# A change to a kernel

A Trainium2 kernel in Tile. Each change is traced through the code before it is run; then its result is given, and at the end why.

## The inputs

The reference program's inputs, by name, type and shape:

~~~text
x: float32 [8, 128, 64, 64]
L0_conv_off_w: float32 [27, 128, 3, 3]
L0_conv_off_b: float32 [27]
L0_conv_w: float32 [128, 128, 3, 3]
L0_conv_b: float32 [128]
L0_conv_gamma: float32 [128]
L0_conv_beta: float32 [128]
L1_conv_gate_w: float32 [4, 128]
L1_conv_gate_b: float32 [4]
L1_conv_gate_bias: float32 [4]
L1_conv_expert_w: float32 [4, 128, 128, 3, 3]
L1_conv_expert_b: float32 [4, 128]
L1_conv_shared_w: float32 [128, 128, 3, 3]
L1_conv_shared_b: float32 [128]
~~~

## The kernel

This version passes the check below. Parts that the changes do not touch are left out, as marked.

~~~python
from contextlib import ExitStack
import concourse.bass as bass
import concourse.tile as tile
from concourse import mybir
from concourse._compat import with_exitstack
from concourse.masks import make_identity
F32 = mybir.dt.float32
I32 = mybir.dt.int32
AF = mybir.ActivationFunctionType
ALU = mybir.AluOpType
AX = mybir.AxisListType
PSUM = bass.MemoryType.PSUM
DRAM = bass.MemoryType.DRAM
P = 128
H = W = 64
HW = H * W
HP = WP = H + 2
TAPS = 9
NT = HW // P
CH = 512
NCH = HW // CH
TPC = CH // P
TH = NT // 2
NQ = HP * WP // P
TQ = 4
MARGIN = WP + 1
NE = 4
TOPK = 2
GN_EPS = 1e-5
BN_EPS = 1e-5
REACH = 2
NR = 2 * REACH + 1
T = 6
Q = T + 2 * REACH
QQ = Q * Q
NT1 = (H + 2) // T
WB = W + 2
ROWPAD = REACH + 1
NQI = H + 2 * ROWPAD
YSTEP = TAPS * WB
XSTEP = TAPS * T
GROW = NR * YSTEP
HROW = NT1 * NR * XSTEP
LATER = 4
WP6 = W + 2 * ROWPAD
# ... lines 46 to 64 left out
):
    nc = tc.nc
    B = x.shape[0]
    const = ctx.enter_context(tc.tile_pool(name="const", bufs=1))
    small = ctx.enter_context(tc.tile_pool(name="small", bufs=2))
    dram = ctx.enter_context(tc.tile_pool(name="dram", bufs=1, space=DRAM))
    ps_s = ctx.enter_context(tc.tile_pool(name="ps_s", bufs=1, space=PSUM))
    gsel = const.tile([P, 32, 4], F32, name="gsel")
# ... lines 73 to 82 left out
    nhalf = const.tile([P, 1], F32, name="nhalf")
    nc.gpsimd.memset(nhalf, -0.5)
    db_sb = const.tile([P, 1], F32, name="db_sb")
    gamma_sb = const.tile([P, 1], F32, name="gamma_sb")
    beta_sb = const.tile([P, 1], F32, name="beta_sb")
    ydram = [dram.tile([P, HW], F32, name=f"yd{b}") for b in range(B)]
    ymv = const.tile([P, 2], F32, name="ymv")
    def rsqrt(dst, var, eps):
        ve = small.tile([P, 1], F32, name="ve")
        nc.vector.tensor_scalar(ve, var, eps, None, ALU.add)
        nc.gpsimd.tensor_tensor(dst, ve, nhalf, ALU.pow)
    def group_affine(stats, scale=None, shift=None):
        mv = small.tile([P, 2], F32, name="mv")
        nc.vector.bn_aggr(mv, stats)
        pm = ps_s.tile([P, 4], F32, name="pm", tag="pss")
        nc.tensor.matmul(pm[:, 0:1], lhsT=gsel, rhs=mv[:, 0:1], start=True, stop=True)
        d = small.tile([P, 1], F32, name="d")
        nc.vector.tensor_tensor(d, mv[:, 0:1], pm[:, 0:1], ALU.subtract)
        e = small.tile([P, 1], F32, name="e")
        nc.vector.scalar_tensor_tensor(e, d, d, mv[:, 1:2], ALU.mult, ALU.add)
        pv = ps_s.tile([P, 4], F32, name="pv", tag="pss")
        nc.tensor.matmul(pv[:, 0:1], lhsT=gsel, rhs=e, start=True, stop=True)
        gm = small.tile([P, 1], F32, name="gm")
        nc.vector.tensor_tensor(gm, mv[:, 0:1], d, ALU.subtract)
        if scale is None:
            scale = small.tile([P, 1], F32, name="scale")
            shift = small.tile([P, 1], F32, name="shift")
        rsqrt(scale, pv[:, 0:1], GN_EPS)
        nc.vector.scalar_tensor_tensor(shift, gm, -1.0, scale, ALU.mult, ALU.mult)
        pooled = small.tile([P, 1], F32, name="pooled")
        nc.vector.tensor_tensor(pooled, d, scale, ALU.mult)
        return scale, shift, pooled
    def clear_border(t):
        nc.gpsimd.memset(t[:, 0, :], 0.0)
        nc.gpsimd.memset(t[:, HP - 1, :], 0.0)
        nc.gpsimd.memset(t[:, 1 : HP - 1, 0:1], 0.0)
        nc.gpsimd.memset(t[:, 1 : HP - 1, WP - 1 : WP], 0.0)
    def padded(pool, name):
        t = pool.tile([P, HP, WP], F32, name=name)
        clear_border(t)
        return t
    rowwise = [dram.tile([27, HW], F32, name=f"rowwise{b}") for b in range(B)]
    colwise = [dram.tile([TAPS, W, H], F32, name=f"colwise{b}") for b in range(B)]
    tables_of = [[dram.tile([NQI * max(GROW, HROW)], F32, name=f"tab{a}{i}") for i in range(2)] for a in "yx"]
    y_table, x_table = ([t[b % 2] for b in range(B)] for t in tables_of)
    steps = const.tile([P, NR], F32, name="steps")
    for r in range(NR):
        nc.gpsimd.memset(steps[:, r : r + 1], float(REACH - r))
    ones_r = const.tile([P, 1], F32, name="ones_r")
    nc.gpsimd.memset(ones_r, 0.0)
    for j in range(4):
        nc.gpsimd.memset(ones_r[32 * j : 32 * j + 18], 1.0)
    most = const.tile([P, B], F32, name="most")
    pads = [const.tile([P, NQI, W], F32, name=f"pad{i}") for i in range(2)]
    count_i = const.tile([1, 1], I32, name="count_i")
    def dense():
        with ExitStack() as st:
            st.enter_context(tc.manual_schedule())
            a1 = st.enter_context(tc.tile_pool(name="d1", bufs=1))
            a2 = st.enter_context(tc.tile_pool(name="d2", bufs=2))
            a3 = st.enter_context(tc.tile_pool(name="d3", bufs=2))
            a6 = st.enter_context(tc.tile_pool(name="d6", bufs=5))
            ps_c = st.enter_context(tc.tile_pool(name="ps_c", bufs=2, space=PSUM))
            ps_q = st.enter_context(tc.tile_pool(name="ps_q", bufs=3, space=PSUM))
            ps_y = st.enter_context(tc.tile_pool(name="ps_y", bufs=1, space=PSUM))
            ps_t = st.enter_context(tc.tile_pool(name="ps_t", bufs=1, space=PSUM))
            picked = [a1.tile([P, NT1, Q, Q], F32, name=f"picked{i}") for i in range(2)]
            for t in pads:
                nc.gpsimd.memset(t[:, 0:ROWPAD], 0.0)
                nc.gpsimd.memset(t[:, ROWPAD + H :], 0.0)
            for t in picked:
                nc.gpsimd.memset(t[:, 0, :, 0:ROWPAD], 0.0)
                nc.gpsimd.memset(t[:, NT1 - 1, :, Q - ROWPAD :], 0.0)
            offw_sb = a1.tile([P, TAPS, 32], F32, name="offw_sb")
            nc.gpsimd.memset(offw_sb[:, :, 27:32], 0.0)
            offu_sb = [a1.tile([P, 3, 32], F32, name=f"offu_sb{i}") for i in range(2)]
            offb_sb = a1.tile([P, 1], F32, name="offb_sb")
            nc.gpsimd.memset(offb_sb, 0.0)
            ident = a1.tile([P, P], F32, name="ident")
            nc.gpsimd.memset(ident, 1.0)
# ... lines 163 to 166 left out
            combos = [a1.tile([P, H // 2, W], F32, name=f"combo{i}") for i in range(2)]
            flat = combos[1].rearrange("p h w -> p (h w)")
            off_y, mask = (
                flat[0:WB, i * YSTEP : (i + 1) * YSTEP].rearrange(
                    "p (u v j) -> p u v j", u=3, v=3
                )
                for i in range(2)
            )
            off_x = flat[0:WB, 2 * YSTEP : 2 * YSTEP + TAPS * (WP6 - 1) + ROWPAD]
            x_wts = [a1.tile([P, NT1, T, TAPS, T], F32, name=f"xwts{i}") for i in range(3)]
            y_wts = [a1.tile([P, T, TAPS, WB], F32, name=f"ywts{i}") for i in range(2)]
            for t in (y_wts[0], x_wts[0]):
                nc.gpsimd.memset(t, 0.0)
            samples = [a1.tile([P, TAPS, T + 2, WB], F32, name=f"samples{i}") for i in range(2)]
            dw_sb = a1.tile([P, TAPS, P], F32, name="dw_sb")
            ystats = a1.tile([P, B, NT1, 6], F32, name="ystats")
            ymvs = a1.tile([P, B, 2], F32, name="ymvs")
            xts, ss = {}, {}
            bands = [(b, j) for b in range(B) for j in range(NT1)]
            def tables(b):
                def pause(n):
                    for _ in range(n):
                        yield
                if b == B:
                    return
                pad = pads[b % 2]
                others = (nc.sync, nc.sync) if b else (nc.scalar, nc.gpsimd)
                for q in range(4):
                    rows = slice(16 * q, 16 * q + 16)
                    nc.sync.dma_start(
                        out=pad[:, ROWPAD + 16 * q : ROWPAD + 16 * q + 16],
                        in_=x[b].rearrange("c (h w) -> c h w", w=W)[:, rows],
                    )
                    yield from pause(5)
                yield from pause(3)
                stats = small.tile([P, NCH, 6], F32, name="stats")
                part = [
                    pad[:, ROWPAD + 8 * c : ROWPAD + 8 * c + 8].rearrange("p h w -> p (h w)")
                    for c in range(NCH)
                ]
# ... lines 207 to 209 left out
                mv = small.tile([P, 2], F32, name="mv")
                nc.vector.bn_aggr(mv, stats)
                yield from pause(3)
                pm = ps_s.tile([P, 4], F32, name="pm", tag="pss")
                nc.tensor.matmul(pm[:, 0:1], lhsT=gsel, rhs=mv[:, 0:1], start=True, stop=True)
                yield from pause(3)
                d = small.tile([P, 1], F32, name="d")
                nc.vector.tensor_tensor(d, mv[:, 0:1], pm[:, 0:1], ALU.subtract)
                ev = small.tile([P, 1], F32, name="e")
                nc.vector.scalar_tensor_tensor(ev, d, d, mv[:, 1:2], ALU.mult, ALU.add)
                gm = small.tile([P, 1], F32, name="gm")
                nc.vector.tensor_tensor(gm, mv[:, 0:1], d, ALU.subtract)
                yield from pause(2)
                pv = ps_s.tile([P, 4], F32, name="pv", tag="pss")
                nc.tensor.matmul(pv[:, 0:1], lhsT=gsel, rhs=ev, start=True, stop=True)
                yield from pause(3)
                ve = small.tile([P, 1], F32, name="ve")
                nc.vector.tensor_scalar(ve, pv[:, 0:1], GN_EPS, None, ALU.add)
                yield from pause(2)
                scale = small.tile([P, 1], F32, name="scale")
                nc.gpsimd.tensor_tensor(scale, ve, nhalf, ALU.pow)
                yield from pause(3)
                shift = small.tile([P, 1], F32, name="shift")
                nc.vector.scalar_tensor_tensor(shift, gm, -1.0, scale, ALU.mult, ALU.mult)
                yield
                for c in range(0, NCH, 2):
                    nc.scalar.activation(part[c], part[c], AF.Identity, bias=shift, scale=scale)
                    nc.vector.tensor_scalar(
                        part[c + 1], part[c + 1], scale, shift, ALU.mult, ALU.add
                    )
                    yield
                yield from pause(2)
                om = a1.tile([P, 2, HW // 4], F32, name="om", tag="om")
# ... lines 243 to 246 left out
                def combine(j):
# ... lines 248 to 251 left out
                    for half in range(2):
                        rows = [
                            pad[:, ROWPAD - 1 + H // 2 * half + i :][:, 0 : H // 2 : 2]
                            for i in (lo, hi)
# ... lines 256 to 262 left out
                weight_of = {
                    0: offw_sb[:, 0:3], 1: offu_sb[0], 2: offu_sb[1], 3: offw_sb[:, 6:9]
                }
                pcs = {}
                def tap(j, kx):
                    if kx == 1:
                        pcs[j] = ps_c.tile([P, CH], F32, name="pc")
                    lo, hi = max(0, 1 - kx), min(W, W + 1 - kx)
                    for q in range(4):
                        nc.tensor.matmul(
                            pcs[j][32 * q : 32 * q + 32].rearrange("p (h w) -> p h w", w=W)[
                                :, :, lo:hi
                            ],
                            lhsT=weight_of[j][:, kx],
                            rhs=combo_of[j][:, 8 * q : 8 * q + 8, lo + kx - 1 : hi + kx - 1],
                            start=(kx == 1), stop=(kx == 2),
                            skip_group_check=True,
                        )
                def taken(j):
                    return pcs.pop(j).rearrange("p (t w) -> p t w", w=W)
                for j in (1, 2):
                    yield from combine(j)
# ... lines 285 to 290 left out
                yield from pause(3)
                nc.scalar.activation(even, taken(1), AF.Identity, bias=offb_sb)
                yield from combine(0)
                yield
# ... lines 295 to 314 left out
                yield
                nc.scalar.copy(omc, omr.rearrange("p (h w) -> p w h", w=W))
                yield from pause(4)
                for j in range(4):
                    nc.sync.dma_start(
                        out=rowwise[b][:, j * HW // 4 : (j + 1) * HW // 4],
                        in_=omr[32 * j : 32 * j + 27],
# ... lines 322 to 326 left out
                nc.vector.tensor_reduce(
                    most[:, b : b + 1], omr, AX.X, ALU.max, apply_absolute_value=True
                )
                if b == 0:
                    for t in (y_wts[1], x_wts[1], x_wts[2]):
                        nc.vector.memset(t, 0.0)
                yield from pause(9)
                for k in range(3):
                    rows = slice(k, k + H)
                    for t, c in ((off_y, 3 * k), (mask, 2 * TAPS + 3 * k)):
                        one = t[rows, 0, k, 0:1]
                        nc.sync.dma_start(
                            out=bass.AP(
                                tensor=one.tensor, offset=one.offset,
                                ap=[list(one.ap[0]), [3 * WB + 1, 3], [1, W]],
                            ),
                            in_=rowwise[b][c : c + 3].rearrange("s (h w) -> h s w", w=W),
                        )
                    one = off_x[rows, k * 3 * (WP6 - 1) + ROWPAD :]
                    others[k % 2].dma_start(
                        out=bass.AP(
                            tensor=one.tensor, offset=one.offset,
                            ap=[list(one.ap[0]), [WP6, 3], [1, H]],
                        ),
                        in_=colwise[b][k::3].rearrange("s w h -> w s h"),
                    )
                yield from pause(14)
                nc.scalar.activation(mask, mask, AF.Sigmoid)
                if b:
                    work = a1.tile([WB, 2, 2, YSTEP], F32, name="work", tag="om")
                    tents = [[work[:, a, i % 2] for i in range(NR)] for a in range(2)]
                else:
                    tents = []
                    for t in samples:
                        flat = t.rearrange("p k r w -> p (k r w)")
                        tents.append(
                            [flat[0:WB, i * YSTEP : (i + 1) * YSTEP] for i in range(NR)]
                        )
                one = off_x[:, ROWPAD:]
                by_bands = bass.AP(
                    tensor=one.tensor, offset=one.offset,
                    ap=[list(one.ap[0]), [T, NT1], [WP6 - 1, TAPS], [1, T]],
                )
                def store(i):
                    r = NR - 1 - i
                    nc.sync.dma_start(
                        out=bass.AP(
                            tensor=y_table[b].tensor,
                            offset=y_table[b].offset + i * GROW + r * YSTEP,
                            ap=[[GROW, WB], [1, YSTEP]],
                        ),
                        in_=tents[0][i],
                    )
                    nc.sync.dma_start(
                        out=bass.AP(
                            tensor=x_table[b].tensor,
                            offset=x_table[b].offset + i * HROW + r * XSTEP,
                            ap=[[HROW, WB], [NR * XSTEP, NT1], [1, XSTEP]],
                        ),
                        in_=tents[1][i].rearrange("p (n k) -> p n k", n=NT1),
                    )
                for i in range(NR):
                    ty, tx = tents[0][i], tents[1][i]
                    step = steps[0:WB, i : i + 1]
                    nc.scalar.activation(
                        tx.rearrange("p (n k j) -> p n k j", n=NT1, j=T), by_bands, AF.Abs, bias=step
                    )
                    dy, at = off_y.rearrange("p u v j -> p (u v j)"), REACH - i
                    nc.vector.tensor_scalar(ty, dy, -1.0, float(1 - at), ALU.mult, ALU.add)
                    yield
                    nc.scalar.activation(tx, tx, AF.Relu, bias=1.0, scale=-1.0)
                    nc.vector.scalar_tensor_tensor(ty, dy, float(1 + at), ty, ALU.add, ALU.min)
                    yield
                    nc.vector.scalar_tensor_tensor(
                        ty, ty, 0.0, mask.rearrange("p u v j -> p (u v j)"), ALU.max, ALU.mult
                    )
                    if i:
                        store(i - 1)
                    yield from pause(2)
                store(NR - 1)
            def load_y(g, r, engine):
                if g >= len(bands):
                    return
                b, j = bands[g]
                engine.dma_start(
                    out=y_wts[g % 2][r * Q : (r + NR) * Q, r].rearrange("p b c -> p (b c)"),
                    in_=bass.AP(
                        tensor=y_table[b].tensor,
                        offset=y_table[b].offset + (T * j + r) * GROW + (NR - 1) * YSTEP,
                        ap=[[GROW - YSTEP, NR], [0, Q], [1, YSTEP]],
                    ),
                )
            def load_x(g, q, engine):
                if g >= len(bands):
                    return
                b, j = bands[g]
                lo, hi = max(0, q - 2 * REACH), min(T, q + 1)
                r = lo - q + 2 * REACH
                engine.dma_start(
                    out=x_wts[g % 3][q:QQ:Q, :, lo:hi].rearrange(
                        "p t a b c -> p t (a b c)"
                    ),
                    in_=bass.AP(
                        tensor=x_table[b].tensor,
                        offset=x_table[b].offset + q * HROW + (j * NR + r) * XSTEP,
                        ap=[[0, Q], [T * HROW, NT1], [1, (hi - lo) * XSTEP]],
                    ),
                )
            def pick(g):
                b, j = bands[g]
                rows = pads[b % 2][:, T * j : T * j + Q]
                one = rows[:, 0:1, T - ROWPAD : T - ROWPAD + 1]
                nc.scalar.copy(
                    picked[g % 2][:, 1 : NT1 - 1],
                    bass.AP(
                        tensor=one.tensor, offset=one.offset,
                        ap=[list(one.ap[0]), [T, NT1 - 2], [W, Q], [1, Q]],
                    ),
                )
                for t, x0, n0 in ((0, ROWPAD, 0), (NT1 - 1, 0, W - Q + ROWPAD)):
                    nc.scalar.copy(
                        picked[g % 2][:, t, :, x0 : x0 + Q - ROWPAD],
                        rows[:, :, n0 : n0 + Q - ROWPAD],
                    )
            def pixels(g):
                xts[g] = a2.tile([P, NT1, P], F32, name="xt")
                for c0 in range(0, NT1, 4):
                    n = min(4, NT1 - c0)
                    pt = ps_t.tile([P, 4, P], F32, name="pt")
                    for c in range(n):
                        nc.tensor.transpose(
                            pt[0:QQ, c],
                            picked[g % 2][:, c0 + c].rearrange("p y x -> p (y x)"),
                            ident,
                        )
                        if c % 2 or c == n - 1:
                            yield
                    nc.scalar.copy(xts[g][0:QQ, c0 : c0 + n], pt[0:QQ, 0:n])
                    yield
                    yield
            def weights(n):
                if n >= len(bands) * NT1:
                    return
                g, c = divmod(n, NT1)
                s = a6.tile([P, TAPS, T, T], F32, name="s")
                nc.vector.tensor_tensor(
                    s[0:QQ],
                    x_wts[g % 3][0:QQ, c].rearrange("p a k r -> p k r a"),
                    y_wts[g % 2][0:QQ, :, :, T * c : T * c + T].rearrange("p r k a -> p k r a"),
                    ALU.mult,
                )
                ss[n] = s
            def sample(n):
                g, c = divmod(n, NT1)
                pq = ps_q.tile([P, TAPS, T, T], F32, name="pq")
                nc.tensor.matmul(
                    pq.rearrange("p k r a -> p (k r a)"),
                    lhsT=xts[g][0:QQ, c],
                    rhs=ss.pop(n)[0:QQ].rearrange("p k r a -> p (k r a)"),
                    start=True, stop=True,
                )
                nc.scalar.copy(samples[g % 2][:, :, 2 : T + 2, T * c : T * c + T], pq)
            def conv(g, i, py):
                b, j = bands[g]
                ky, kx = 2 - i // 3, i % 3
                n = 3 * kx + ky
                first = 0 if j else 2
                nc.tensor.matmul(
                    py[:, first:],
                    lhsT=dw_sb[:, 3 * ky + kx],
                    rhs=samples[g % 2][:, n, first + ky : T + ky, kx : kx + W],
                    start=(i == 0), stop=(i == TAPS - 1),
                )
            def finish(g, py):
                b, j = bands[g]
                first = 0 if j else 2
                y = a3.tile([P, T, W], F32, name="y")
                nc.scalar.activation(y[:, first:], py[:, first:], AF.Identity, bias=db_sb)
                yield
                flat = y[:, first:].rearrange("p h w -> p (h w)")
                nc.vector.bn_stats(ystats[:, b, j, :], flat)
                yield
                yield
                r0 = T * j - 2 + first
                nc.sync.dma_start(out=ydram[b][:, r0 * W : (T * j - 2 + T) * W], in_=flat)
            LOADS = 17
            made, later = tables(0), tables(1)
            for _ in range(LOADS):
                next(made)
            nc.sync.dma_start(out=offw_sb[:, :, 0:27], in_=off_w)
            for j in range(4):
                nc.sync.dma_start(
                    out=offb_sb[32 * j : 32 * j + 27], in_=off_b.rearrange("a s -> s a")
                )
            def reach():
                near = a1.tile([P, B], F32, name="near")
                nc.vector.tensor_scalar(near, most, float(REACH), None, ALU.is_lt)
                pn = ps_s.tile([P, B], F32, name="pn", tag="pss")
                nc.tensor.matmul(pn[0:1], lhsT=ones_r, rhs=near, start=True, stop=True)
                count = a1.tile([1, 1], F32, name="count")
                nc.vector.tensor_reduce(count, pn[0:1], AX.X, ALU.add)
                nc.vector.tensor_copy(count_i, count)
            u1, u2 = offu_sb
            nc.gpsimd.tensor_tensor(u2, offw_sb[:, 0:3], offw_sb[:, 6:9], ALU.add)
            nc.gpsimd.tensor_tensor(u1, u2, offw_sb[:, 3:6], ALU.add)
            nc.gpsimd.tensor_tensor(u2, u2, offw_sb[:, 3:6], ALU.subtract)
            for u in offu_sb:
                nc.gpsimd.tensor_scalar(u, u, 0.5, None, ALU.mult)
            nc.sync.dma_start(out=dw_sb, in_=dw)
            for t, src in ((db_sb, db), (gamma_sb, gamma), (beta_sb, beta)):
                nc.sync.dma_start(out=t, in_=src)
            for _ in range(LOADS):
                next(later)
# ... lines 540 to 543 left out
            for q in range(Q):
                load_x(0, q, (nc.sync, nc.scalar, nc.gpsimd)[q % 3])
            for r in range(T):
                load_y(1, r, nc.gpsimd)
            for q in range(Q):
                load_x(1, q, nc.sync)
            for g in range(2):
                pick(g)
            for _ in pixels(0):
                pass
            AHEAD = 3
# ... lines 555 to 557 left out
            for g in range(len(bands) + 1):
                b, j = bands[g] if g < len(bands) else (B, 0)
                if g:
                    py = ps_y.tile([P, T, W], F32, name="py")
                if j == NT1 - 2:
                    for _ in made:
                        pass
                    made = tables(b + 2) if b + 2 < B else iter(())
                turned = pixels(g + 1) if g + 1 < len(bands) else iter(())
                for c in range(NT1):
                    if g < len(bands):
                        n = g * NT1 + c
                        weights(n + AHEAD)
                        sample(n)
                        if c < 2:
                            load_x(g + 2, 2 * c, nc.gpsimd)
                            load_x(g + 2, 2 * c + 1, nc.gpsimd)
                        elif c < NT1 - AHEAD:
                            load_x(g + 2, c + 2, nc.gpsimd)
                        else:
                            for r in range(2 * (c - NT1 + AHEAD), 2 * (c - NT1 + AHEAD) + 2):
                                load_y(g + 2, r, nc.gpsimd)
                    next(ended, None)
                    if c == 1 and j:
                        nc.scalar.copy(
                            samples[g % 2][:, :, 0:2], samples[(g - 1) % 2][:, :, T : T + 2]
                        )
                    if g and c > 1:
                        conv(g - 1, c - 2, py)
                    next(turned, None)
                    for _ in range(1 + (c % 3 == 2)):
                        next(made, None)
                    if c == 5 and g + 2 < len(bands):
                        pick(g + 2)
                    if c == 7 and j == 1 and b:
# ... lines 593 to 595 left out
                for _ in turned:
                    pass
                xts.pop(g - 1, None)
                if g:
                    ended = finish(g - 1, py)
# ... lines 601 to 603 left out
            mstats = a1.tile([P, 6], F32, name="mstats")
            nc.vector.bn_stats(mstats, ymvs[:, :, 0])
            vsum = a1.tile([P, 1], F32, name="vsum")
            nc.vector.tensor_reduce(vsum, ymvs[:, :, 1], AX.X, ALU.add)
            nc.vector.bn_aggr(ymv, mstats)
            nc.vector.scalar_tensor_tensor(
                ymv[:, 1:2], vsum, 1.0 / B, ymv[:, 1:2], ALU.mult, ALU.add
            )
    def general():
        with ExitStack() as st:
            a1 = st.enter_context(tc.tile_pool(name="g1", bufs=1))
            a2 = st.enter_context(tc.tile_pool(name="g2", bufs=2))
            gp = st.enter_context(tc.tile_pool(name="gp", bufs=8))
            ap4 = st.enter_context(tc.tile_pool(name="ap4", bufs=4))
            gdram = st.enter_context(tc.tile_pool(name="gdram", bufs=1, space=DRAM))
            ps_o = st.enter_context(tc.tile_pool(name="ps_o", bufs=1, space=PSUM))
            ps_x = st.enter_context(tc.tile_pool(name="ps_x", bufs=1, space=PSUM))
            ps_t = st.enter_context(tc.tile_pool(name="ps_t", bufs=2, space=PSUM))
            ps_y = st.enter_context(tc.tile_pool(name="ps_y", bufs=2, space=PSUM))
            ystats = a1.tile([P, B * NCH, 6], F32, name="ystats")
            ident = a1.tile([P, P], F32, name="ident")
            make_identity(nc, ident)
            offw_sb = a1.tile([P, TAPS, 27], F32, name="offw_sb")
            nc.sync.dma_start(out=offw_sb, in_=off_w)
            pad = padded(a1, "pad")
            nc.sync.dma_start(
                out=pad[:, 1 : H + 1, 1 : W + 1], in_=x[0].rearrange("c (h w) -> c h w", w=W)
            )
            base = a1.tile([P, NT, 27], F32, name="base")
            gi = a1.tile([P, NT, 3, 3], I32, name="gi", tag="fl_i")
            bb = a1.tile([P, 27], F32, name="bb")
            nc.sync.dma_start(out=bb, in_=off_b.partition_broadcast(P))
            for half in range(2):
                rows = slice(64 * half, 64 * half + 64)
                nc.gpsimd.iota(
                    gi[rows], pattern=[[2, NT], [1, 3], [0, 3]], base=half - 1, channel_multiplier=0
                )
            nc.vector.tensor_copy(base[:, :, 0:9], gi.rearrange("p t a b -> p t (a b)"))
            gj = a1.tile([P, NT, 3, 3], I32, name="gj", tag="fl_i")
            for half in range(2):
                rows = slice(64 * half, 64 * half + 64)
                nc.gpsimd.iota(
                    gj[rows], pattern=[[0, NT], [0, 3], [1, 3]], base=-1, channel_multiplier=1
                )
            nc.vector.tensor_copy(base[:, :, 9:18], gj.rearrange("p t a b -> p t (a b)"))
# ... lines 649 to 652 left out
            tables = [gdram.tile([MARGIN + HP * WP, 4 * P], F32, name=f"table{i}") for i in range(2)]
            views = [t.rearrange("r (s c) -> r s c", c=P) for t in tables]
            rest = HP * WP - NQ * P
            zeros = a1.tile([MARGIN, P], F32, name="zeros")
# ... lines 657 to 665 left out
            dw_sb = a1.tile([P, TAPS, P], F32, name="dw_sb")
            nc.sync.dma_start(out=dw_sb, in_=dw)
            def prepare(b, made):
# ... lines 669 to 672 left out
                stats = small.tile([P, NCH, 6], F32, name="stats")
# ... lines 674 to 680 left out
                wts = a2.tile([P, NT, TAPS, 4], F32, name="wts")
                idx = a2.tile([P, NT, TAPS], I32, name="idx")
                for h in range(2):
                    po = ps_o.tile([P, TH, 27], F32, name="po")
                    for c in range(TH // TPC):
                        pc = ps_o.tile([27, CH], F32, name="pc")
# ... lines 687 to 696 left out
                        oc = a2.tile([27, CH], F32, name="oc", bufs=1)
# ... lines 698 to 704 left out
                    om = a1.tile([P, TH, 27], F32, name="om")
# ... lines 706 to 710 left out
                    fl_i = a1.tile([P, TH, 18], I32, name="fl_i")
                    nc.vector.tensor_copy(fl_i, pos)
                    fl = a1.tile([P, TH, 18], F32, name="fl")
                    nc.vector.tensor_copy(fl, fl_i)
                    up = a1.tile([P, TH, 18], F32, name="up")
# ... lines 716 to 720 left out
                    lin = a1.tile([P, TH, TAPS], F32, name="lin")
# ... lines 722 to 725 left out
                    wy = a1.tile([P, TH, 18], F32, name="wy")
# ... lines 727 to 739 left out
                for q in range(0, NQ, TQ):
                    n = min(TQ, NQ - q)
                    tq = a2.tile([P, TQ, P], F32, name="tq")
                    for q4 in range(0, n, 4):
                        n4 = min(4, n - q4)
                        px = ps_x.tile([P, 4, P], F32, name="px")
# ... lines 746 to 756 left out
            def sample(b, wts, idx, between):
                for g in range(NCH):
                    py = ps_y.tile([P, CH], F32, name="py")
                    for k in range(TAPS):
                        pt = ps_t.tile([P, TPC, P], F32, name="pt")
                        for j in range(TPC):
                            t = g * TPC + j
                            quad = gp.tile([P, 4 * P], F32, name="quad")
                            nc.gpsimd.indirect_dma_start(
                                out=quad,
                                out_offset=None,
                                in_=tables[b % 2],
                                in_offset=bass.IndirectOffsetOnAxis(ap=idx[:, t, k : k + 1], axis=0),
                            )
                            acc = ap4.tile([P, P], F32, name="acc")
                            nc.scalar.activation(
                                acc, quad[:, 0:P], AF.Copy, scale=wts[:, t, k, 0:1]
                            )
                            for s in range(1, 4):
                                nc.vector.scalar_tensor_tensor(
                                    acc, quad[:, s * P : (s + 1) * P], wts[:, t, k, s : s + 1], acc,
                                    ALU.mult, ALU.add,
                                )
                            nc.tensor.transpose(pt[:, j, :], acc, ident)
                        val = ap4.tile([P, CH], F32, name="val", bufs=2)
                        nc.scalar.copy(val, pt.rearrange("p j c -> p (j c)"))
                        nc.tensor.matmul(
                            py, lhsT=dw_sb[:, k, :], rhs=val, start=(k == 0), stop=(k == TAPS - 1)
                        )
                    y = a2.tile([P, CH], F32, name="yg")
                    nc.scalar.activation(y, py, AF.Identity, bias=db_sb)
                    nc.vector.bn_stats(ystats[:, b * NCH + g, :], y)
                    nc.sync.dma_start(out=ydram[b][:, g * CH : (g + 1) * CH], in_=y)
                    next(between, None)
                    next(between, None)
# ... lines 792 to 800 left out
    def layer1():
        yscale = small.tile([P, 1], F32, name="yscale")
        rsqrt(yscale, ymv[:, 1:2], BN_EPS)
        nc.vector.tensor_tensor(yscale, yscale, gamma_sb, ALU.mult)
        yshift = small.tile([P, 1], F32, name="yshift")
        nc.vector.tensor_tensor(yshift, ymv[:, 0:1], yscale, ALU.mult)
        nc.vector.tensor_tensor(yshift, beta_sb, yshift, ALU.subtract)
        with ExitStack() as st:
            st.enter_context(tc.manual_schedule())
            b1 = st.enter_context(tc.tile_pool(name="b1", bufs=1))
            b2 = st.enter_context(tc.tile_pool(name="b2", bufs=2))
            ps_m = st.enter_context(tc.tile_pool(name="ps_m", bufs=7, space=PSUM))
            NG = 4
            TR = H // 2 // NG
            ident = b1.tile([P, P], F32, name="ident")
# ... lines 816 to 820 left out
            lower = b1.tile([P, NE, NE], F32, name="lower")
# ... lines 822 to 829 left out
            x1s = inside[0], b1.tile([P, HW], F32, name="x1")
            xts = inside[1], b1.tile([P, HW], F32, name="xt")
            def load(b):
                if b >= B:
                    return
                x1, xt = x1s[b % 2], xts[b % 2]
                for q in range(4):
                    part = slice(q * HW // 4, (q + 1) * HW // 4)
                    nc.sync.dma_start(out=x1[:, part], in_=ydram[b][:, part])
                    nc.sync.dma_start(out=xt[:, part], in_=x[b, :, part])
                loaded[b] = x1, xt
            load(0)
            sw_sb = b1.tile([P, TAPS, P], F32, name="sw_sb")
            ew_sb = b1.tile([P, NE, TAPS, P], F32, name="ew_sb")
            gw_sb = b1.tile([P, NE], F32, name="gw_sb")
            gb_sb = b1.tile([P, NE], F32, name="gb_sb")
            gbias_sb = b1.tile([P, NE], F32, name="gbias_sb")
            eb_sb = b1.tile([P, NE], F32, name="eb_sb")
            sb_sb = b1.tile([P, 1], F32, name="sb_sb")
# ... lines 849 to 859 left out
            def prepare(b, made):
                x1, xt = loaded.pop(b)
                stats = small.tile([P, NCH, 6], F32, name="stats")
# ... lines 863 to 873 left out
                mv = small.tile([P, 2], F32, name="mv")
                nc.vector.bn_aggr(mv, stats)
                yield
                pm = ps_s.tile([P, 4], F32, name="pm", tag="pss")
                nc.tensor.matmul(pm[:, 0:1], lhsT=gsel, rhs=mv[:, 0:1], start=True, stop=True)
                yield
                d = small.tile([P, 1], F32, name="d")
                nc.vector.tensor_tensor(d, mv[:, 0:1], pm[:, 0:1], ALU.subtract)
                ev = small.tile([P, 1], F32, name="e")
                nc.vector.scalar_tensor_tensor(ev, d, d, mv[:, 1:2], ALU.mult, ALU.add)
                gm = small.tile([P, 1], F32, name="gm")
                nc.vector.tensor_tensor(gm, mv[:, 0:1], d, ALU.subtract)
                yield
                pv = ps_s.tile([P, 4], F32, name="pv", tag="pss")
                nc.tensor.matmul(pv[:, 0:1], lhsT=gsel, rhs=ev, start=True, stop=True)
                yield
                scale = small.tile([P, 1], F32, name="scale")
                rsqrt(scale, pv[:, 0:1], GN_EPS)
                yield
                shift = small.tile([P, 1], F32, name="shift")
                nc.vector.scalar_tensor_tensor(shift, gm, -1.0, scale, ALU.mult, ALU.mult)
                pooled = small.tile([P, 1], F32, name="pooled")
                nc.vector.tensor_tensor(pooled, d, scale, ALU.mult)
                inv = small.tile([P, 1], F32, name="inv")
                nc.vector.reciprocal(inv, scale)
                def normalise(c):
                    nc.scalar.activation(
                        pad2[:, 1 + 8 * c : 9 + 8 * c, 1 : W + 1],
                        x1[:, c * CH : (c + 1) * CH].rearrange("p (h w) -> p h w", w=W),
                        AF.Identity, bias=shift, scale=scale,
                    )
                yield
                pg = ps_s.tile([P, NE], F32, name="pg", tag="pss")
# ... lines 907 to 911 left out
                score = small.tile([P, NE], F32, name="score")
# ... lines 913 to 916 left out
                biased = small.tile([P, NE], F32, name="biased")
# ... lines 918 to 920 left out
                ahead = small.tile([P, NE, NE], F32, name="ahead")
                nc.vector.tensor_tensor(ahead, others, mine, ALU.is_equal)
                nc.vector.tensor_tensor(ahead, ahead, lower, ALU.mult)
                more = small.tile([P, NE, NE], F32, name="more")
# ... lines 925 to 928 left out
                rank = small.tile([P, NE], F32, name="rank")
                nc.vector.tensor_reduce(rank, ahead, AX.X, ALU.add)
                wd = small.tile([P, NE], F32, name="wd")
# ... lines 932 to 934 left out
                tot = small.tile([P, 1], F32, name="tot")
# ... lines 936 to 938 left out
                mb = small.tile([P, NE], F32, name="mb")
                nc.vector.tensor_tensor(mb, eb_sb, wd, ALU.mult)
                bmix = small.tile([P, 1], F32, name="bmix")
# ... lines 942 to 945 left out
                vs = [b1.tile([P, 4 * TR, WP], F32, name="v", bufs=6) for _ in range(NG)]
# ... lines 947 to 959 left out
                wmix = b2.tile([P, 3, 3, P], F32, name="wmix")
                u1 = b2.tile([P, 3, P], F32, name="u1")
                u2 = b2.tile([P, 3, P], F32, name="u2")
# ... lines 963 to 998 left out
            for b in range(B):
# ... lines 1000 to 1002 left out
                for g in range(NG):
                    yo = b2.tile([P, TR, 2, W], F32, name="yo")
                    part = {}
                    def collect(j, pc, g=g, b=b, yo=yo, part=part, bmix=bmix):
                        if j == 1:
                            part["t"] = b2.tile([P, TR, W], F32, name="t1")
                            nc.scalar.activation(part["t"], pc, AF.Identity, bias=bmix, scale=0.5)
                        elif j == 2:
                            for name, sign in (("s", 0.5), ("d", -0.5)):
                                part[name] = b2.tile([P, TR, W], F32, name=name + "12")
# ... lines 1013 to 1017 left out
                        else:
# ... lines 1019 to 1023 left out
                            )
                    def product(j, kx, pc):
                        rows = {
                            0: slice(0, 2 * TR, 2), 1: slice(2 * TR, 3 * TR),
                            2: slice(3 * TR, 4 * TR), 3: slice(1, 2 * TR, 2),
                        }[j]
                        nc.tensor.matmul(
                            pc, lhsT=us[j][:, kx], rhs=vs[g][:, rows, kx : kx + W],
                            start=(kx == 0), stop=(kx == 2),
                        )
                    order = (1, 2, 0, 3)
                    pcs = {}
                    if b == g == 0:
                        pcs = {j: ps_m.tile([P, TR, W], F32, name="pc") for j in order}
# ... lines 1038 to 1040 left out
                    for j in order:
                        pc = pcs.get(j)
                        if pc is None:
                            pc = ps_m.tile([P, TR, W], F32, name="pc")
# ... lines 1045 to 1062 left out
def kernel(**inputs):
# ... lines 1064 to 1071 left out
    rows = list(range(0, 18, 2)) + list(range(1, 18, 2)) + list(range(18, 27))
# ... lines 1073 to 1075 left out
        ("off_w", taps(a["L0_off_w"])[rows].transpose(1, 2, 0)),
# ... lines 1077 to 1091 left out
    for name, v in laid:
        v = _np.ascontiguousarray(v)
        arrays[f"in_{name}_dram"] = v
        args.append(
            nc.dram_tensor(
# ... lines 1097 to 1099 left out
    args.append(
        nc.dram_tensor(
# ... lines 1102 to 1109 left out
~~~

## The check

Each version is built for the chip and then run in the instruction-level simulator with its race detector on. The run must end, and the outputs must be finite and agree with the reference within bounds. A version can fail by a data race, a semaphore race, a deadlock, NaN or inf, wrong values, a read of memory that it has not written, or a refusal by the build. The simulator fills memory that was never written with NaN and refuses most reads of bytes that still belong to an earlier tile. Tile gives a tile its slot at its first write; tiles of one tag take their slots in the order in which the code first writes them, while other ready work may be reordered; a deadlock over slots is found when the kernel is built. The race detector takes semaphore waits and drains, with what follows from them, as order. Queue order serves between TensorE's matmuls and transposes, except in the row-tile case below; on another engine it does not order a compute instruction's write after an earlier compute instruction's read, whatever the distance. It also counts as data races, when nothing orders them, two engines on one PSUM bank and 32-partition quadrant, reads included; two matmuls from different row tiles of one tiling mode into one bank and quadrant; and two Pool instructions in which different Q7 cores both read or both write the same 16 partitions, the cores being counted from each operand's start partition. A wait on an engine's compute instruction covers its earlier compute instructions. Most reads of SBUF or PSUM bytes last written under another tensor's name are refused, padding included.

## Change 1, to the kernel above

~~~diff
--- before.py
+++ after.py
@@ -172,12 +172,13 @@
                 )
                 for i in range(2)
             )
+            tent_y = combos[0].rearrange("p h w -> p (h w)")[0:WB, 0:YSTEP]
             off_x = flat[0:WB, 2 * YSTEP : 2 * YSTEP + TAPS * (WP6 - 1) + ROWPAD]
-            x_wts = [a1.tile([P, NT1, T, TAPS, T], F32, name=f"xwts{i}") for i in range(3)]
-            y_wts = [a1.tile([P, T, TAPS, WB], F32, name=f"ywts{i}") for i in range(2)]
+            x_wts = [a1.tile([P, NT1, T, T, TAPS], F32, name=f"xwts{i}") for i in range(3)]
+            y_wts = [a1.tile([P, T, 3, WB, 3], F32, name=f"ywts{i}") for i in range(2)]
             for t in (y_wts[0], x_wts[0]):
                 nc.gpsimd.memset(t, 0.0)
-            samples = [a1.tile([P, TAPS, T + 2, WB], F32, name=f"samples{i}") for i in range(2)]
+            samples = [a1.tile([P, T + 2, 3, WB, 3], F32, name=f"samples{i}") for i in range(2)]
             dw_sb = a1.tile([P, TAPS, P], F32, name="dw_sb")
             ystats = a1.tile([P, B, NT1, 6], F32, name="ystats")
             ymvs = a1.tile([P, B, 2], F32, name="ymvs")
@@ -332,21 +333,21 @@
                         nc.vector.memset(t, 0.0)
                 yield from pause(9)
                 for k in range(3):
-                    rows = slice(k, k + H)
+                    rows = slice(2 - k, 2 - k + H)
                     for t, c in ((off_y, 3 * k), (mask, 2 * TAPS + 3 * k)):
-                        one = t[rows, 0, k, 0:1]
+                        one = t[rows, 0, k, 2:3]
                         nc.sync.dma_start(
                             out=bass.AP(
                                 tensor=one.tensor, offset=one.offset,
-                                ap=[list(one.ap[0]), [3 * WB + 1, 3], [1, W]],
+                                ap=[list(one.ap[0]), [3 * WB - 1, 3], [1, W]],
                             ),
                             in_=rowwise[b][c : c + 3].rearrange("s (h w) -> h s w", w=W),
                         )
-                    one = off_x[rows, k * 3 * (WP6 - 1) + ROWPAD :]
+                    one = off_x[rows, k * (WP6 - 1) + ROWPAD + 2 :]
                     others[k % 2].dma_start(
                         out=bass.AP(
                             tensor=one.tensor, offset=one.offset,
-                            ap=[list(one.ap[0]), [WP6, 3], [1, H]],
+                            ap=[list(one.ap[0]), [3 * (WP6 - 1) - 1, 3], [1, H]],
                         ),
                         in_=colwise[b][k::3].rearrange("s w h -> w s h"),
                     )
@@ -358,14 +359,14 @@
                 else:
                     tents = []
                     for t in samples:
-                        flat = t.rearrange("p k r w -> p (k r w)")
+                        flat = t.rearrange("p r y w x -> p (r y w x)")
                         tents.append(
                             [flat[0:WB, i * YSTEP : (i + 1) * YSTEP] for i in range(NR)]
                         )
                 one = off_x[:, ROWPAD:]
                 by_bands = bass.AP(
                     tensor=one.tensor, offset=one.offset,
-                    ap=[list(one.ap[0]), [T, NT1], [WP6 - 1, TAPS], [1, T]],
+                    ap=[list(one.ap[0]), [T, NT1], [1, T], [WP6 - 1, TAPS]],
                 )
                 def store(i):
                     r = NR - 1 - i
@@ -389,16 +390,20 @@
                     ty, tx = tents[0][i], tents[1][i]
                     step = steps[0:WB, i : i + 1]
                     nc.scalar.activation(
-                        tx.rearrange("p (n k j) -> p n k j", n=NT1, j=T), by_bands, AF.Abs, bias=step
+                        tx.rearrange("p (n j k) -> p n j k", n=NT1, j=T), by_bands, AF.Abs, bias=step
                     )
                     dy, at = off_y.rearrange("p u v j -> p (u v j)"), REACH - i
-                    nc.vector.tensor_scalar(ty, dy, -1.0, float(1 - at), ALU.mult, ALU.add)
+                    nc.vector.tensor_scalar(tent_y, dy, -1.0, float(1 - at), ALU.mult, ALU.add)
                     yield
                     nc.scalar.activation(tx, tx, AF.Relu, bias=1.0, scale=-1.0)
-                    nc.vector.scalar_tensor_tensor(ty, dy, float(1 + at), ty, ALU.add, ALU.min)
+                    nc.vector.scalar_tensor_tensor(
+                        tent_y, dy, float(1 + at), tent_y, ALU.add, ALU.min
+                    )
                     yield
                     nc.vector.scalar_tensor_tensor(
-                        ty, ty, 0.0, mask.rearrange("p u v j -> p (u v j)"), ALU.max, ALU.mult
+                        ty.rearrange("p (v j u) -> p v j u", v=3, u=3),
+                        tent_y.rearrange("p (u v j) -> p v j u", u=3, v=3), 0.0,
+                        mask.rearrange("p u v j -> p v j u"), ALU.max, ALU.mult,
                     )
                     if i:
                         store(i - 1)
@@ -409,7 +414,7 @@
                     return
                 b, j = bands[g]
                 engine.dma_start(
-                    out=y_wts[g % 2][r * Q : (r + NR) * Q, r].rearrange("p b c -> p (b c)"),
+                    out=y_wts[g % 2][r * Q : (r + NR) * Q, r].rearrange("p a b c -> p (a b c)"),
                     in_=bass.AP(
                         tensor=y_table[b].tensor,
                         offset=y_table[b].offset + (T * j + r) * GROW + (NR - 1) * YSTEP,
@@ -468,33 +473,49 @@
                 if n >= len(bands) * NT1:
                     return
                 g, c = divmod(n, NT1)
-                s = a6.tile([P, TAPS, T, T], F32, name="s")
+                s = a6.tile([P, 3 * T, T, 3], F32, name="s")
                 nc.vector.tensor_tensor(
                     s[0:QQ],
-                    x_wts[g % 3][0:QQ, c].rearrange("p a k r -> p k r a"),
-                    y_wts[g % 2][0:QQ, :, :, T * c : T * c + T].rearrange("p r k a -> p k r a"),
+                    x_wts[g % 3][0:QQ, c].rearrange("p a r (y x) -> p (r y) a x", x=3),
+                    y_wts[g % 2].rearrange("p r y a x -> p (r y) a x")[
+                        0:QQ, :, T * c : T * c + T
+                    ],
                     ALU.mult,
                 )
                 ss[n] = s
             def sample(n):
                 g, c = divmod(n, NT1)
-                pq = ps_q.tile([P, TAPS, T, T], F32, name="pq")
+                j = bands[g][1]
+                def asked(t, m0):
+                    m1, k0, k1 = m0 + 3 * T, 0, 3 * T
+                    if j == 0:
+                        m0 += 2
+                    if j == NT1 - 1:
+                        m1 -= 2
+                    if c == 0:
+                        k0 += 2
+                    if c == NT1 - 1:
+                        k1 -= 2
+                    return t[:, m0:m1, k0:k1]
+                pq = ps_q.tile([P, 3 * T, 3 * T], F32, name="pq")
                 nc.tensor.matmul(
-                    pq.rearrange("p k r a -> p (k r a)"),
+                    asked(pq, 0),
                     lhsT=xts[g][0:QQ, c],
-                    rhs=ss.pop(n)[0:QQ].rearrange("p k r a -> p (k r a)"),
+                    rhs=asked(ss.pop(n)[0:QQ].rearrange("p m a x -> p m (a x)"), 0),
                     start=True, stop=True,
                 )
-                nc.scalar.copy(samples[g % 2][:, :, 2 : T + 2, T * c : T * c + T], pq)
+                rows = samples[g % 2].rearrange("p r y w x -> p (r y) (w x)")
+                nc.scalar.copy(
+                    asked(rows[:, :, 3 * T * c : 3 * T * (c + 1)], 6), asked(pq, 0)
+                )
             def conv(g, i, py):
                 b, j = bands[g]
                 ky, kx = 2 - i // 3, i % 3
-                n = 3 * kx + ky
                 first = 0 if j else 2
                 nc.tensor.matmul(
                     py[:, first:],
                     lhsT=dw_sb[:, 3 * ky + kx],
-                    rhs=samples[g % 2][:, n, first + ky : T + ky, kx : kx + W],
+                    rhs=samples[g % 2][:, first + ky : T + ky, 2 - ky, kx : kx + W, 2 - kx],
                     start=(i == 0), stop=(i == TAPS - 1),
                 )
             def finish(g, py):
@@ -513,11 +534,20 @@
             made, later = tables(0), tables(1)
             for _ in range(LOADS):
                 next(made)
-            nc.sync.dma_start(out=offw_sb[:, :, 0:27], in_=off_w)
+            raw = combos[0].rearrange("p h w -> p (h w)")
+            raw_w = raw[:, 0 : TAPS * 27].rearrange("p (k s t) -> p k s t", s=3, t=TAPS)
+            raw_b = raw[0:1, TAPS * 27 : TAPS * 27 + 27].rearrange("p (s t) -> p s t", t=TAPS)
+            nc.sync.dma_start(out=raw_w.rearrange("p k s t -> p k (s t)"), in_=off_w)
+            nc.sync.dma_start(out=raw_b.rearrange("p s t -> p (s t)"), in_=off_b)
+            reversed_w = offw_sb[:, :, 0:27].rearrange("p k (s t) -> p k s t", t=TAPS)
+            offb_row = raw[0:1, TAPS * 30 : TAPS * 33]
+            reversed_b = offb_row.rearrange("p (s t) -> p s t", t=TAPS)
+            for k in range(TAPS):
+                nc.scalar.copy(reversed_w[:, :, :, k], raw_w[:, :, :, TAPS - 1 - k])
+            for k in range(TAPS):
+                nc.scalar.copy(reversed_b[:, :, k], raw_b[:, :, TAPS - 1 - k])
             for j in range(4):
-                nc.sync.dma_start(
-                    out=offb_sb[32 * j : 32 * j + 27], in_=off_b.rearrange("a s -> s a")
-                )
+                nc.sync.dma_start(out=offb_sb[32 * j : 32 * j + 27], in_=offb_row)
             def reach():
                 near = a1.tile([P, B], F32, name="near")
                 nc.vector.tensor_scalar(near, most, float(REACH), None, ALU.is_lt)
@@ -580,7 +610,7 @@
                     next(ended, None)
                     if c == 1 and j:
                         nc.scalar.copy(
-                            samples[g % 2][:, :, 0:2], samples[(g - 1) % 2][:, :, T : T + 2]
+                            samples[g % 2][:, 0:2], samples[(g - 1) % 2][:, T : T + 2]
                         )
                     if g and c > 1:
                         conv(g - 1, c - 2, py)
~~~

### Trace

1. Hunks in order.
- Tiles: adds `tent_y` on `combos[0]`. `x_wts` ends in `T, T, TAPS`, `y_wts` in `3, WB, 3`, and `samples` becomes `[P, T + 2, 3, WB, 3]`.
- Offset DMAs: partition shift `2 - k`, start element 2, steps `3 * WB - 1` and `3 * (WP6 - 1) - 1`.
- Tents: flattening of `samples`, order of `by_bands`, and `tent_y` as intermediate, permuted into `ty`.
- `load_y`: flattening only.
- `weights`, `sample`, `conv`: `s` and `pq` become 18 x 18, and `asked` trims edges on the first and last band and column block. `conv` indexes by `2 - ky`, `2 - kx`.
- Setup: `off_w` and `off_b` go through `combos[0]`, and scalar copies reverse the taps.
- Carry copy: `samples[...][:, 0:2]` from `[:, T : T + 2]`.

2. Setup bytes. `raw_w` takes elements 0..242 of `combos[0]`, `raw_b` 243..269, `offb_row` 270..296, out of 2048. They are disjoint. Each is written under the `combos[0]` name before it is read: the DMAs fill `raw_w` and `raw_b`, and the nine copies per group fill `reversed_w` and `offb_row`. Columns 27:32 of `offw_sb` still come from the memset. Could `combine` already be using `combos[0]`? `made` has advanced 17 yields, and the x loads alone take 24 (four times one DMA and `pause(5)` is 20 yields, then 3 more), so `combine` comes later, and Tile orders its write after these reads.

3. `offb_row` is [1, 27] and the destination is [27, 1]. Is unequal shape refused? `load_y` in the passing version already pairs a [50, 594] destination with a [5, 10, 594] source, so unequal shape alone is not refused. Both sides here hold 27.

4. Tap mapping. After reversal, row `3k+s` holds ky=2-k, kx=2-s. The destination partition offset is 2-k=ky. Column start is 2 with `[3*WB - 1, 3]`: s=0 lands at u=0, j=2; s=2 lands at 2+2*197=398, that is 2*198+2, at u=2, j=2.

5. That last sum omits the slice's nature: step 3*WB-1 is 197, and 2+394=396 is the correct total, equal to 2*198+0, so u=2, j=0=kx. Step 4's figure was arithmetic slip; the mapping holds. For `off_x`, index 3s+k is at base `k*69+3+2+s*206`. The largest is 143+412+63=618, inside 624, and its row offset is 2-s=ky. `by_bands` reaches 3+60+5+552=620, also inside.

6. Tents. `tx` as (n j k) is 11*6*9=594, matching `by_bands`. `ty` (v j u) is 3*66*3=594, and each operand of the final vector instruction has three free dims. All start at partition 0. `combos[0]` is free then: the generator's `combine` calls precede this point, and Tile tracks later writes. What `combine` writes is partly left out, so whether stale values in `combos[1]` are finite rests on the same whole-tile reads of `off_y` and `mask` as before.

7. `weights`. In `x_wts`, r has stride 9 and y stride 3, so (r y) merges to 18 steps of 3; a has stride 54 and x stride 1. In `y_wts`, r stride 594 and y stride 198 merge. Both give [100, 18, 6, 3], equal to `s`. `load_x` still writes XSTEP=54 per column, now ordered (row, tap), as the table stores it.

8. `sample`. `pq` takes 324*4=1296 bytes, in one 2 KiB bank, as the Trainium skill's PSUM page requires of a matmul output. `asked(pq, 0)` is both written by the matmul and read by the copy with the same bounds, so no unwritten PSUM is read. The destination adds 6 = two rows of three y groups.

9. Does `conv` read only trimmed-in elements? On band 0, ky=0 reads row 2, y'=2, index 8 = 6+2, present. On the last band, ky=2 reads row 7, y'=0, index 21, the last one below 22. kx=0 reads column 0 with x'=2, and kx=2 reads column 65 with x'=0; both kept. Those reads are covered.

10. Who else reads `samples`? The carry copy: `samples[g % 2][:, 0:2], samples[(g - 1) % 2][:, T : T + 2]`. It takes all 2*594 elements per partition of rows 6 and 7. At g=1, c=1, the source is `samples[0]`, after `sample(0)` to `sample(10)`. For c=0, `k0 += 2` leaves flat (w x) elements 0 and 1 unwritten in every (r y) row. For c=10, `k1 -= 2` leaves 196 and 197 unwritten.

11. Is there another writer of those bytes? The b=0 tents fill `flat[0:WB, 0 : 5*594]`, elements 0..2969 on partitions 0..65. Rows 6 and 7 begin at 6*594=3564, beyond the tents; partitions 66..127 have none at all. The printed memsets, those of `y_wts`, `x_wts`, `picked`, `pads`, `offw_sb` and `offb_sb` among them, do not name `samples`. The former `sample` copied the whole `pq` into every column block, so the former carry copy had all its bytes written; it needed no clearing. No changed line adds one. Thus element 3564 of `samples[0]`, for example, is unwritten when ACT reads it.

12. Do the unwritten values matter numerically? The copied elements at columns 0 and 65 are exactly those that `conv` skips (x'=0,1 at column 0, x'=1,2 at column 65). So no NaN reaches `py` or an output by that way. The fault is the read itself.

13. Remaining places. The carry copy's destination and `sample`'s writes (rows 2..7) are disjoint. The dependency between `conv(g-1)` reads and `sample(g+1)` writes on a shared tile is Tile's to order. Tile sizes are unchanged: `samples` stays 4752 elements, `s` and `pq` 324, so space is unaffected.

14. Weighing. Tap reversal, table layouts, PSUM use and space all close. The carry copy on the second band reads never-written edge elements of `samples[0]`, on every schedule, before any output. Some left-out lines could clear `samples`, but nothing printed shows it and the former layout did not need it. The forecast is a refused read of unwritten memory; a NaN report on the way is the nearest alternative, and a pass follows only if those bytes were cleared unseen or the copy is tolerated.

Verdict before the run: it reads memory that it has not written, or goes out of bounds (chance of passing: 22 in 100).

### Result

The version read memory that it had not written, or went out of bounds.

~~~text
RuntimeError: Attempt to read data for sbuf tensor samples0_174 (id: 32) accessed memory that's partially uninitialized
~~~

## Trying a fix

Steps 10 and 11 found this: the message's `samples0` is `samples[0]`, read by the carry copy whose flat elements 0, 1, 196 and 197 `asked` left unwritten. The repair can bound the copy to 2:196, which `conv` never exceeds; apart from the reads of the b=0 tents, no other printed whole-row read of `samples` remains.

~~~diff
--- before.py
+++ after.py
@@ -611,5 +611,10 @@
                     if c == 1 and j:
                         nc.scalar.copy(
-                            samples[g % 2][:, 0:2], samples[(g - 1) % 2][:, T : T + 2]
+                            samples[g % 2].rearrange("p r y w x -> p (r y) (w x)")[
+                                :, 0:6, 2 : 3 * WB - 2
+                            ],
+                            samples[(g - 1) % 2].rearrange("p r y w x -> p (r y) (w x)")[
+                                :, 3 * T : 3 * T + 6, 2 : 3 * WB - 2
+                            ],
                         )
                     if g and c > 1:
~~~

Source rows 18 to 23, elements 2 to 195, are all written by the eleven copies of any band that is carried; only the last band trims rows 22 and 23, and it is never carried. `conv` reads at lowest element 2 and at highest 195. Both sides hold 6 by 194, and no space is added. The remaining risk is a later fault in the strided `conv` reads or in the values, which the stopped run hid. Chance of passing: 86 in 100.

The patched version passed the check.

The pass confirms that narrowing both sides of the carry to elements 2 to 195 removes the refused read, and that the outputs stay within bounds in the simulator; the patched version was not run on a chip. The patch cures that read: it no longer touches the unwritten edges. It adds no instruction, and gives up only edge elements that `conv` skips. No other printed place needs mending.

## Why change 1 failed

The rule is the checker's: an engine copy's read of memory never written is refused, whether or not its value is used. In the passing kernel `sample` copied the whole `pq` into every column block, which filled the carried rows. By the code a chip would copy stale values that nothing uses, so only the checker objects (not run on a chip).

The trace in hindsight. The forecast was right, for the right cause. Steps 10 and 11 decided it: the full-width carry against the trimmed writes, then the search for another writer. Step 12 also saw correctly that no value reaches `py`. Step 2 is false in "the x loads alone take 24": 20 yields and 3 more make 23, still above 17. Step 4's 398 for `2+2*197` is false; the sum is 396, u=2, j=0, as step 5 corrected. Step 2's order against `combine` and step 6's free `combos[0]` leaned on partly left-out lines; the patched version's pass bears them out in the simulator, along with the tap mapping and the unequal DMA shapes. The doubt whether left-out lines clear `samples` is settled by the refused read: they do not clear all the bytes that the carry read.

To carry over. When a change trims the writes of a tile to the elements its final consumer needs, compare the trimmed range with every other read of that tile, above all whole-row copies between double buffers.
